# A change to a kernel

A Trainium2 kernel in raw Bass. Each change is traced through the code before it is run; then its result is given, and at the end why.

## The kernel

This version passes the check below. Parts that the changes do not touch are left out, as marked.

~~~python
import numpy as np
import concourse.bass as bass
from concourse import mybir
from contextlib import ExitStack
F32 = mybir.dt.float32
F32R = mybir.dt.float32r
BF16 = mybir.dt.bfloat16
U32 = mybir.dt.uint32
U16 = mybir.dt.uint16
F16 = mybir.dt.float16
ALU = mybir.AluOpType
ACT = mybir.ActivationFunctionType
AX_X = mybir.AxisListType.X
P = 128
# ... lines 15 to 21 left out
ONES = 49152.0
# ... lines 23 to 29 left out
def due(window, slot, slots, items, first, span=1):
    for back in range(-1, BACK + 1):
        k = slot + slots * back - first
        if 0 <= k < span and 0 <= window - back < items:
            yield Item(window - back), k
def after_first(steps):
    return [(item, k) for item, k in steps if item.n]
# ... lines 37 to 40 left out
    at = 0
    for _ in first:
# ... lines 43 to 45 left out
    for _ in second:
        pass
class Bounds:
    COLUMNS = 5
    def __init__(self, nc, stack, w1, w2, b1, g1, be1):
        def sb(name, shape, dt=F32):
            return stack.enter_context(nc.sbuf_tensor(name, shape, dt))
        def sem(name):
            return stack.enter_context(nc.semaphore(name))
        self.w1, self.w2 = (w.rearrange("r (c n) -> (r c) n", n=512) for w in (w1, w2))
        self.pairs = w2.shape[0] // (2 * P)
        self.mixed_w2 = nc.dram_tensor("mixed_w2", [P, self.pairs, 7, 256], F32, kind="Internal").ap()
        b1_cols, norm_cols = b1.shape[1], g1.shape[0] // P
# ... lines 59 to 72 left out
        self.wo_loaded = sem("wo_loaded")
        self.rows = nc.dram_tensor("scan_rows", [P, self.COLUMNS], F32, kind="Internal").ap()
# ... lines 75 to 77 left out
        self.loaded = [sem(f"scan_loaded{n}") for n in range(2)]
        self.seen = sem("scan_seen")
        self.mixed = sem("w2_mixed")
# ... lines 81 to 91 left out
def attention(nc, stack, xT, cT, weights, biases, ctx_rows, stored, load_wo, load_first, load_second, bounds):
    B, D, S = xT.shape
    KT = D // P
    GROUPS = HEADS // 4
# ... lines 96 to 98 left out
    SLOTS = 12 * GROUPS
# ... lines 100 to 110 left out
    LIN = 48
    OUT = LIN + 4
    MAX_AT = LIN + 25
# ... lines 114 to 122 left out
    V_READY = UNITS.index(("v", QT - 1)) + 1
    FIRST_LOADS = LIN + 4 * UNITS.index(("v", QT - 1)) + 5 - SLOTS
    SECOND_LOADS = FIRST_LOADS + 14
    SCAN_LOAD = 40
    SCAN_LOOK = SLOTS + 2
# ... lines 128 to 133 stand in the diff
    NMAX = len(MAX_UNITS)
    ST_UNITS = [((0, 0),), ((1, 0), (3, 3 * P)), ((2, 0),)]
    ST_WIDTH = [4 * P, 4 * P, 2 * P]
    KINDS = ("c", "x")
    WEIGHTS = ("v", "k", "q")
    FIRST_TURN = [(w, j) for j in range(KT) for w in "vc"]
    FIRST_SPLITS = {LIN + 1: "k", LIN + 5: "q"}
    FIRST_X_SPLIT = LIN + 6
    FIRST_STEPS = 16
    RANGE_STEPS = 7
    RANGE_VALUE = 5
    SHARED_MOVES = {(0, 0): range(1, 12, 2), (0, 1): range(1, 12, 2), (B - 1, 2): range(2, 12, 3),
                    (B - 1, 3): range(2, 12, 3)}
    NCHUNK = 2 * KT
    CONSTS = 7 + 3 + 3 + 2
    PROBS = 4
    def sem(name):
# ... lines 151 to 157 stand in the diff
        sb("feed_own", [P, 16384 + 12288 + 12288 + 8320 + 8192 + 2048], mybir.dt.uint8)
        acts = sb("acts", [P, 2, 2, 2, KT, S], F16)
        raw = {"c": sb("raw_c", [P, KT, S], F32), "x": sb("raw_x", [P, KT, S], F32)}
        W = {w: sb(f"w{w}", [P, 2, KT, D], F16) for w in WEIGHTS}
        stage = sb("stage", [P, 2, 2, 2, S], F16)
        scan = sb("scan", [P, KT, D], F32)
        scan_rows = scan[:, 0:2, :].rearrange("p i n -> p (i n)")[:, 0:Bounds.COLUMNS * P]
        heads_at = sb("heads", [P, GROUPS, 2, 4, S], F16)
        heads = [heads_at[:, (t + 2) % GROUPS, :, :, :] for t in range(GROUPS)]
        probs = sb("probs", [P, PROBS, S], F32)
# ... lines 168 to 175 left out
        identb = sb("identb", [P, P], BF16)
        mask_q = sb("mask_q", [P, S], BF16)
        mask_q0 = sb("mask_q0", [P, P], BF16)
        mask_k = sb("mask_k", [P, 2, P], BF16)
# ... lines 180 to 186 stand in the diff
        weight_least = sb("weight_least", [P, 2], F32)
        weight_scale = sb("weight_scale", [P, 2, 2], F32)
        weight_units = sb("weight_units", [P, 2], F32)
        tops = sb("tops", [P, 2], F32)
# ... lines 191 to 199 left out
        exp_scale = sb("exp_scale", [P, 3], F32)
        value_scale = sb("value_scale", [P, B], F32)
        lin_ps = held.enter_context(nc.psum_tensor("lin_ps", [P, 2, 512], F32))
        max_ps = held.enter_context(nc.psum_tensor("max_ps", [P, 2, 512], F32))
# ... lines 204 to 210 stand in the diff
    const_loaded = sem("const_loaded")
    first_rows = sem("first_rows")
    zero_stored = sem("zero_stored")
# ... lines 214 to 221 stand in the diff
    raw_loaded = {k: [sem(f"raw_loaded_{k}{j}") for j in range(KT)] for k in KINDS}
    top_seen = sem("top_seen")
    top_ready = sem("top_ready")
    top_spread = sem("top_spread")
# ... lines 226 to 249 left out
    def ranged(item, step):
        if item.n == 0:
            return first_step, 2 * FIRST_STEPS
# ... lines 253 to 261 left out
    def sync(sp):
        def load(kind, item, j):
            src = {"c": cT, "x": xT}[kind][item.n, j * P:(j + 1) * P, :]
            sp.dma_start(raw[kind][:, j, :], src).then_inc(raw_loaded[kind][j], 16)
        def load_weight(w, j):
            sp.dma_start(first[:, WEIGHTS.index(w), j, :], weights[w][j * P:(j + 1) * P, :]
                         ).then_inc(first_loaded[w][j], 16)
# ... lines 269 to 272 left out
        for i, w in enumerate("kq"):
            sp.dma_start(bias[:, i, :], biases[w]).then_inc(const_loaded, 16)
        for j in range(KT):
            load_weight("k", j)
# ... lines 277 to 289 stand in the diff
        for src, at in bounds.small_at:
            sp.dma_start(bounds.small[:, at], src).then_inc(bounds.small_loaded, 16)
        for window in range(B + BACK):
            for s in range(SLOTS):
                for t in range(GROUPS):
                    for item, _ in due(window, s, SLOTS, B, CTX_STORE + 12 * t):
                        f = t * 4 * (HD + 1)
                        dst = ctx_rows[item.n * S:(item.n + 1) * S, f:f + 4 * (HD + 1)]
# ... lines 298 to 300 left out
                        sp.dma_start(dst, src).then_inc(stored[t % 2], 16)
                for item, _ in due(window, s, SLOTS, B, ZERO_ROW):
                    for i in range(2):
                        wait_for(sp, stored[i], 16 * GROUPS // 2, item, 16 * GROUPS // 2)
                    if item.n == 0:
                        sp.wait_ge(zero_stored, 16)
                    sp.dma_start(ctx_rows[item.n * S:item.n * S + 1, :], zero_row[:, :]).then_inc(first_rows, 16)
                for item, _ in due(window, s, SLOTS, B, SCAN_LOAD):
                    for n, src in enumerate(bounds.tiles(item.n)):
# ... lines 310 to 312 left out
                        sp.dma_start(scan[:, n, :], src).then_inc(bounds.loaded[n], 16)
                for item, _ in due(window, s, SLOTS, B, MIX_STORE):
                    if item.n < bounds.pairs:
                        blocks = scan[:, :, :].rearrange("p i (h n) -> p (i h) n", n=256)
                        wait_for(sp, bounds.mixed, 5, item, 5)
# ... lines 318 to 326 stand in the diff
                    sp.wait_ge(bounds.spread, 16)
                    sp.dma_start(scan_rows, bounds.rows.rearrange("p c -> (p c)").rearrange("(a n) -> a n", a=1)
                                 .to_broadcast([P, bounds.COLUMNS * P])).then_inc(bounds.gathered, 16)
                for kind in KINDS:
                    for j in range(KT):
                        for item, _ in after_first(due(window, s, SLOTS, B, LOAD[kind][j])):
# ... lines 333 to 342 left out
                if (window, s) == (B, FIRST_LOADS):
                    for i in range(2):
                        sp.wait_ge(stored[i], 16 * GROUPS // 2)
# ... lines 346 to 349 left out
                for item, _ in after_first(due(window, s, SLOTS, B, SPREAD)):
                    wait_for(sp, top_ready, 1, item, 0)
                    sp.dma_start(top_rows, top[:, :]).then_inc(top_spread, 16)
                for item, _ in after_first(due(window, s, SLOTS, B, GATHER)):
                    wait_for(sp, top_spread, 16, item, 0)
                    wait_for(sp, range_step, RANGE_STEPS, item, 1 - 2 * RANGE_STEPS)
                    if item.n == 1:
                        sp.wait_ge(first_step, 2 * FIRST_STEPS)
                    sp.dma_start(gathered[:, 0:P, :].rearrange("p r k -> p (r k)"),
                                 top_rows.rearrange("p k -> (p k)").rearrange("(a n) -> a n", a=1)
                                 .to_broadcast([P, 2 * P])).then_inc(top_gathered, 16)
                for t in range(GROUPS):
                    for item, _ in due(window, s, SLOTS, B, ROW_AT + 12 * t):
                        wait_for(sp, rows_ready, GROUPS, item, t + 1)
                        both = heads[t][96:98, 0, :, :].rearrange("p h (q a n) -> p (h q) a n", a=P // 32, n=32)
                        for a in range(P // 32):
                            sp.dma_start(both[:, :, a, :], rows[32 * a:32 * a + 32, t % 2, :]
# ... lines 367 to 383 stand in the diff
        pool.affine_select(out=mask_q[:, S - P:S], in_=zeros, compare_op=ALU.is_gt, fill=MASKED,
                           base=0, pattern=[[-1, P]], channel_multiplier=1).then_inc(consts, 1)
        pool.affine_select(out=mask_q0[:, :], in_=zeros, compare_op=ALU.is_gt, fill=MASKED,
                           base=0, pattern=[[-1, P]], channel_multiplier=1).then_inc(consts, 1)
        for tile, n in ((mask_k, 2), (mask_k0, 1)):
# ... lines 389 to 397 stand in the diff
                    w = ST_WIDTH[k % 3]
                    wait_for(pool, ph_done, SLOTS, item, k + 1)
                    wait_for(pool, pv_done, SLOTS, item, k + 1 - 4)
                    pool.tensor_tensor(prob_lo[:, k % 4, 0:w], probs[:, k % PROBS, 0:w],
                                       prob_hi[:, k % 4, 0:w], ALU.subtract).then_inc(pl_done, 1)
                for n, (out, in0, op, in1) in enumerate(((4, 0, ALU.add, 1), (5, 2, ALU.add, 3), (6, 1, ALU.add, 2),
                                                         (0, 0, ALU.subtract, 2), (3, 3, ALU.subtract, 1))):
                    for item, _ in due(window, s, SLOTS, B, MIX + 3 * n):
# ... lines 406 to 408 left out
                        if n == 0:
                            for i in range(SCANS):
                                wait_for(pool, bounds.loaded[i], 16, item, 16)
                        if n == 3:
                            wait_for(pool, bounds.seen, 1, item, 1)
# ... lines 414 to 418 left out
    def scalar(act):
        def split(item, kind, j):
            wait_for(act, raw_loaded[kind][j], 16, item, 16)
            act.wait_ge(*ranged(item, 3))
            act.activation(act_part(item, kind, 0)[:, j, :], raw[kind][:, j, :], ACT.Copy,
                           scale=inverse[:, item.n % 3, KINDS.index(kind):KINDS.index(kind) + 1]).then_inc(hi_done, 1)
        def split_weight(w, j):
            i, column = (1, 0) if w == "q" else (0, "kv".index(w))
            act.wait_ge(first_loaded[w][j], 16)
            act.wait_ge(first_step, FIRST_STEPS * i + 10)
            act.activation(W[w][:, 0, j, :], first[:, WEIGHTS.index(w), j, :], ACT.Copy,
                           scale=weight_scale[:, i, column:column + 1]).then_inc(w_hi, 1)
        def split_first_c(j):
            act.wait_ge(raw_loaded["c"][j], 16)
# ... lines 433 to 438 stand in the diff
            else:
                split_weight(w, j)
        for window in range(B + BACK):
            for s in range(SLOTS):
                if SLOTS * window + s in FIRST_SPLITS:
                    for j in range(KT):
                        split_weight(FIRST_SPLITS[SLOTS * window + s], j)
# ... lines 446 to 448 left out
                for n, (kind, t) in enumerate(UNITS):
                    for item, _ in due(window, s, SLOTS, B, OUT + 4 * n):
                        wait_for(act, lin_step, SLOTS, item, 4 * n + 4)
                        if kind == "v":
                            wait_for(act, pv_done, SLOTS, item, 1 - SLOTS)
                            act.activation(V[:, item.parity, t, :, HD + 1:2 * HD + 1],
                                           lin_ps[:, n % 2, :].rearrange("p (h d) -> p h d", d=HD), ACT.Copy
# ... lines 456 to 470 left out
                for kind in KINDS:
                    for j in range(KT):
                        for item, _ in after_first(due(window, s, SLOTS, B, HI_AT[kind][j])):
                            wait_for(act, lin_step, SLOTS, item, -SLOTS)
                            split(item, kind, j)
                for item, k in due(window, s, SLOTS, B, ST_AT + 1, SLOTS):
# ... lines 477 to 479 left out
                    act.activation(prob_hi[:, k % 4, 0:w], probs[:, k % PROBS, 0:w], ACT.Copy).then_inc(ph_done, 1)
                for item, k in due(window, s, SLOTS, B, ST_AT, SLOTS):
# ... lines 482 to 485 left out
                    act.activation(probs[:, k % PROBS, 0:w], st_ps[:, k % 2, 0:w], ACT.Exp, bias=PROB_BIAS,
                                   scale=exp_scale[:, at:at + 1]).then_inc(exp_done, 1)
                yield
    def vector(dve):
        def split(item, kind, j):
            i = KINDS.index(kind)
            wait_for(dve, hi_done, NCHUNK, item, chunk_of(kind, j) + 1)
            dve.scalar_tensor_tensor(out=act_part(item, kind, 1)[:, j, :], in0=raw[kind][:, j, :],
                                     scalar=inverse[:, item.n % 3, i:i + 1], in1=act_part(item, kind, 0)[:, j, :],
                                     op0=ALU.mult, op1=ALU.subtract).then_inc(lo_done, 1)
        def split_weight(w, j):
            i, column = (1, 0) if w == "q" else (0, "kv".index(w))
            dve.wait_ge(w_hi, WEIGHTS.index(w) * KT + j + 1)
            dve.scalar_tensor_tensor(out=W[w][:, 1, j, :], in0=first[:, WEIGHTS.index(w), j, :],
                                     scalar=weight_scale[:, i, column:column + 1], in1=W[w][:, 0, j, :],
                                     op0=ALU.mult, op1=ALU.subtract).then_inc(w_lo, 1)
        def first_look(i, column, half, loaded, tile):
            for one in loaded:
                dve.wait_ge(one, 16)
            dve.tensor_reduce(first_part[:, i, column, half:half + 1],
                              tile[:, 2 * half:2 * half + 2, :].rearrange("p i n -> p (i n)"), AX_X, ALU.max,
                              apply_absolute_value=True).then_inc(first_seen[i], 1)
        def first_bias(i):
            dve.wait_ge(const_loaded, 32)
            dve.tensor_reduce(first_part[:, i, 2, 0:1], bias[:, i, :], AX_X, ALU.max,
                              apply_absolute_value=True).then_inc(first_seen[i], 1)
# ... lines 512 to 524 stand in the diff
            dve.wait_ge(first_step, base + 4)
            dve.reciprocal(weight_least[:, i:i + 1], weight_top[:, i, 0:1]).then_inc(first_step, 1)
            dve.tensor_scalar(weight_power[:, i, :].bitcast(U32), weight_top[:, i, :].bitcast(U32), EXPONENT, None,
                              ALU.bitwise_and).then_inc(first_step, 1)
            dve.wait_ge(first_step, base + 5)
            dve.tensor_tensor(gathered[:, P, i:i + 1], bias_part[:, i:i + 1], weight_least[:, i:i + 1], ALU.mult
                              ).then_inc(first_step, 1)
            dve.wait_ge(first_step, base + 6)
            dve.reciprocal(weight_scale[:, i, :], weight_power[:, i, :]).then_inc(first_step, 1)
            dve.wait_ge(first_step, base + 7)
            dve.tensor_tensor(tops[:, i:i + 1], seen[:, 0:1], gathered[:, P, i:i + 1], ALU.max
                              ).then_inc(first_step, 1)
            dve.wait_ge(first_step, base + 8)
            dve.tensor_tensor(weight_scale[:, i, :], weight_scale[:, i, :], weight_units[:, :], ALU.mult
                              ).then_inc(first_step, 1)
            dve.wait_ge(first_step, base + 9)
            dve.tensor_scalar(power[:, 0, i:i + 1].bitcast(U32), tops[:, i:i + 1].bitcast(U32), EXPONENT, None,
                              ALU.bitwise_and).then_inc(first_step, 1)
            dve.wait_ge(first_step, base + 10)
            dve.tensor_scalar(scaled_bias[:, i, :], bias[:, i, :], weight_scale[:, i, 0:1], None, ALU.mult
                              ).then_inc(first_step, 1)
            dve.wait_ge(first_step, base + 11)
            dve.reciprocal(inverse[:, 0, i:i + 1], power[:, 0, i:i + 1]).then_inc(first_step, 1)
            dve.wait_ge(first_step, base + 13)
            dve.tensor_scalar(act_bias[:, 0, i, :], scaled_bias[:, i, :], inverse[:, 0, i:i + 1], None, ALU.mult
                              ).then_inc(first_step, 1)
            if i == 0:
                dve.tensor_scalar(value_unit[:, :], weight_power[:, 0, 1:2], 1.0 / VALUE_TOP, None, ALU.mult
                                  ).then_inc(first_step, 1)
                dve.wait_ge(first_step, base + 15)
                dve.tensor_tensor(value_scale[:, 0:1], power[:, 0, 0:1], value_unit[:, :], ALU.mult
                                  ).then_inc(first_step, 1)
            else:
                dve.scalar_tensor_tensor(out=exp_unit[:, :], in0=weight_power[:, 0, 0:1],
                                         scalar=SCALE / HEAD_TOP ** 2, in1=weight_power[:, 1, 0:1],
                                         op0=ALU.mult, op1=ALU.mult).then_inc(first_step, 1)
                dve.wait_ge(first_step, base + 15)
                dve.scalar_tensor_tensor(out=exp_scale[:, 0:1], in0=power[:, 0, 0:1], scalar=exp_unit[:, :],
                                         in1=power[:, 0, 1:2], op0=ALU.mult, op1=ALU.mult).then_inc(first_step, 1)
        def ranges(item):
            base, at = RANGE_STEPS * (item.n - 1), item.n % 3
            wait_for(dve, top_gathered, 16, item, 0)
            if item.n == 1:
                dve.wait_ge(first_step, 2 * FIRST_STEPS)
            dve.tensor_reduce(tops[:, :], gathered[:, :, :].rearrange("p r k -> p k r"), AX_X, ALU.max
                              ).then_inc(range_step, 1)
            dve.wait_ge(range_step, base + 1)
            dve.tensor_scalar(power[:, at, :].bitcast(U32), tops[:, :].bitcast(U32), EXPONENT, None, ALU.bitwise_and
                              ).then_inc(range_step, 1)
            dve.wait_ge(range_step, base + 2)
# ... lines 575 to 579 left out
            dve.wait_ge(range_step, base + 3)
# ... lines 581 to 583 left out
        def scales(dve):
            w1, w2, b1, norm, wo = (bounds.top[:, n:n + 1] for n in range(5))
# ... lines 586 to 589 left out
            dve.tensor_scalar(value[:, 4:5], wo, 1e-12, None, ALU.max).then_inc(bounds.step, 1)
# ... lines 591 to 618 left out
        dve.memset(first_part[:, :, :, :], 0.0).then_inc(first_cleared, 1)
        dve.memset(weight_units[:, 0:1], HEAD_TOP).then_inc(first_cleared, 1)
        dve.memset(weight_units[:, 1:2], VALUE_TOP).then_inc(first_cleared, 1)
        dve.memset(bounds.top[:, 0:SCANS], 0.0).then_inc(bounds.cleared, 1)
        dve.wait_ge(first_cleared, 3)
        for half in range(2):
            first_look(0, 3, half, first_loaded["v"][2 * half:2 * half + 2], first[:, 0, :, :])
            first_look(0, 0, half, raw_loaded["c"][2 * half:2 * half + 2], raw["c"])
        for i in range(2):
            first_bias(i)
# ... lines 629 to 651 stand in the diff
                if (window, s) == (0, SLOTS - 1):
                    dve.wait_ge(bounds.small_loaded, 16 * len(bounds.small_at))
# ... lines 654 to 664 stand in the diff
                    dve.tensor_reduce(bounds.part[:, :], scan[:, 0:SCANS, :].rearrange("p i n -> p (i n)"), AX_X, ALU.max,
                                      apply_absolute_value=True).then_inc(bounds.seen, 1)
                    wait_for(dve, bounds.seen, 1, item, 1)
# ... lines 668 to 674 stand in the diff
                if (window, s) == (B, SCAN_LOOK - SLOTS + 10):
                    dve.wait_ge(bounds.gathered, 16)
                    dve.tensor_reduce(bounds.top[:, :], scan_rows.rearrange("p (r c) -> p c r", c=bounds.COLUMNS), AX_X,
                                      ALU.max).then_inc(bounds.kept, 1)
                for h in range(HEADS):
                    t, i = h // 4, h % 4
                    o = o_ps[:, h % 2, 0:QT * VW].rearrange("p (q w) -> p q w", w=VW)
                    for item, _ in due(window, s, SLOTS, B, PV_AT + 3 * h + 3):
                        wait_for(dve, pv_done, SLOTS, item, 3 * h + 3)
                        if i == 0:
                            wait_for(dve, stored[t % 2], 32, item, 16 * (t // 2))
                            if t == 0 and item.n == 0:
                                dve.wait_ge(zero_stored, 16)
                        dve.tensor_reduce(octx[:, t % 2, :, i, :], o.rearrange("p q (c d) -> p q d c", c=2),
                                          AX_X, ALU.add).then_inc(o_out, 1)
                for t in range(GROUPS):
                    for item, _ in due(window, s, SLOTS, B, ROW_AT + 12 * t):
# ... lines 692 to 695 left out
                        dve.tensor_scalar(hi, by_head, -1.0 / ONES, None, ALU.mult).then_inc(neg_step, 1)
                        wait_for(dve, neg_step, 2 * GROUPS, item, 2 * t + 1)
                        dve.scalar_tensor_tensor(out=lo, in0=by_head, scalar=-1.0 / ONES, in1=hi,
# ... lines 699 to 704 left out
                for kind in KINDS:
                    for half in range(2):
                        for item, _ in after_first(due(window, s, SLOTS, B, LOOK[kind][half])):
                            for j in (2 * half, 2 * half + 1):
                                wait_for(dve, raw_loaded[kind][j], 16, item, 16)
                            wait_for(dve, top_ready, 1, item, -1)
                            dve.tensor_reduce(top_parts[:, KINDS.index(kind), half:half + 1],
                                              raw[kind][:, 2 * half:2 * half + 2, :].rearrange("p i n -> p (i n)"),
                                              AX_X, ALU.max, apply_absolute_value=True).then_inc(top_seen, 1)
                for item, _ in after_first(due(window, s, SLOTS, B, TOPS)):
                    wait_for(dve, top_seen, 4, item, 0)
                    wait_for(dve, top_spread, 16, item, -16)
                    dve.tensor_reduce(top[:, :], top_parts[:, :, :], AX_X, ALU.max).then_inc(top_ready, 1)
                for item, _ in after_first(due(window, s, SLOTS, B, RANGE)):
                    ranges(item)
                for kind in KINDS:
                    for j in range(KT):
                        for item, _ in after_first(due(window, s, SLOTS, B, LO_AT[kind][j])):
# ... lines 723 to 740 left out
                for t in range(GROUPS):
                    for item, k in due(window, s, SLOTS, B, MAX_AT + 12 * t, 12):
                        if k < NMAX:
# ... lines 744 to 749 left out
                            scores = max_ps[:, (MAX_AT + 12 * t + k) % 2, 0:len(hs) * w]
                            scores = scores.rearrange("p (h n) -> p h n", n=w)
                            if q == 0:
                                dve.tensor_reduce(maxima[:, t % 2, 0, :], scores, AX_X, ALU.max
# ... lines 754 to 763 left out
    def tensor(pe):
        def scores_for_max(item, t, k):
# ... lines 766 to 768 left out
            if item.n == 0 and (t, k) == (0, 0):
                pe.wait_ge(consts, CONSTS)
# ... lines 771 to 774 left out
            for a, i in enumerate(hs):
                last = pe.matmul(max_ps[:, bank, a * w:(a + 1) * w], heads[t][0:96, 0, i, q * P:(q + 1) * P],
                                 heads[t][0:96, 1, i, 0:w], start=(a == 0), stop=(q > 0 and a == len(hs) - 1),
                                 skip_group_check=True)
            if q == 0:
                last = pe.matmul(max_ps[:, bank, :].rearrange("p (h n) -> p h n", n=P), identb[:, :],
                                 mask_q0[:, :].unsqueeze(1).to_broadcast([P, 4, P]), start=False, stop=True,
                                 skip_group_check=True)
            last.then_inc(max_done, 1)
        def linear(window, s):
            for n, (kind, t) in enumerate(UNITS):
                for item, j in due(window, s, SLOTS, B, LIN + 4 * n, 4):
# ... lines 787 to 790 left out
                    if first_item and t == 0:
                        pe.wait_ge(w_lo, KT * WEIGHTS.index(kind) + j + 1)
# ... lines 793 to 809 left out
        def transposed_scores(window, s):
            for item, k in due(window, s, SLOTS, B, ST_AT, SLOTS):
# ... lines 812 to 815 left out
                for m, (kt, at) in enumerate(ST_UNITS[c]):
                    w = S - kt * P
                    pe.matmul(st_ps[:, k % 2, at:at + w], heads[t][0:98, 1, i, kt * P:(kt + 1) * P],
# ... lines 819 to 839 left out
        def masks(window, s):
            for item, k in due(window, s, SLOTS, B, ST_AT, SLOTS):
                unit = ST_UNITS[k % 3]
                tiles = st_ps[:, k % 2, :].rearrange("p (c n) -> p c n", n=P)[:, 0:KT:unit[-1][1] // P or KT, :]
# ... lines 844 to 851 stand in the diff
                masks(window, s)
                values(window, s)
                yield
    programs = Programs(sync, gpsimd, scalar, vector, tensor)
# ... lines 856 to 879 left out
class Early:
    def __init__(self, nc, stack, d):
        self.RAW, self.U = 6, 2
        with ExitStack() as place:
            def sb(name, shape, dt=F32):
                return place.enter_context(nc.sbuf_tensor(name, shape, dt))
            sb("at_Wo", [P, 8192], mybir.dt.uint8)
            self.wo_raw = sb("wo_raw", [P, d // P, d])
            self.vec = {v: sb("vec_" + v, [P, d]) for v in FIRST_VECTORS + FRONT_VECTORS + BACK_VECTORS}
            self.raw = sb("raw2", [P, self.RAW, d])
            self.o_in = sb("o_in", [P, self.U, d + d // 32])
            self.x_in = sb("x_in", [P, self.U, d])
        self.stored = [stack.enter_context(nc.semaphore(f"stored{i}")) for i in range(2)]
        self.raw_loaded = [stack.enter_context(nc.semaphore(f"w_loaded{i}")) for i in range(self.RAW)]
        self.o_loaded = [stack.enter_context(nc.semaphore(f"o_loaded{u}")) for u in range(self.U)]
        self.x_loaded = stack.enter_context(nc.semaphore("x_loaded"))
        self.columns_loaded = stack.enter_context(nc.semaphore("columns_loaded"))
        self.first_loaded = stack.enter_context(nc.semaphore("bo_loaded"))
        self.front_loaded = stack.enter_context(nc.semaphore("front_loaded"))
        self.back_loaded = stack.enter_context(nc.semaphore("back_loaded"))
    def load_blocks(self, sp, u, rows, loaded, f=32):
        for b in range(P // 32):
            src = rows.rearrange("(a t) (j b f) -> b t j a f", t=32, f=f, b=P // 32)[b]
            dst = self.o_in[32 * b:32 * b + 32, u, 0:16 * f].rearrange("t (j a f) -> t j a f", f=f, a=P // 32)
            sp.dma_start(dst, src).then_inc(loaded[u], 16)
    def load_tokens(self, sp, ctx_rows, x):
# ... lines 906 to 914 stand in the diff
        self.load_blocks(sp, 1, ctx_rows[P:2 * P, :], self.o_loaded, 33)
        for tile, src in columns:
            sp.dma_start(tile[:, :], src).then_inc(self.columns_loaded, 16)
    def load_vectors(self, sp, vectors, names, loaded):
        for v in names:
            src = vectors[v].rearrange("(a n) -> a n", a=1)
            sp.dma_start(self.vec[v][:, :], src.to_broadcast([P, src.shape[1]])).then_inc(loaded, 16)
# ... lines 922 to 924 left out
def feed(nc, stack, vectors, ctx_rows, x, w1, w2, b1c, bvc, early, out, bounds, before):
    N, D = x.shape
    FF = w1.shape[1]
    KT, FT = D // P, FF // P
    U = early.U
    T = U * P
    CHUNKS = N // T
    SLOTS = FT
# ... lines 933 to 951 left out
    RAW = early.RAW
# ... lines 953 to 958 left out
    def sem(name):
        return stack.enter_context(nc.semaphore(name))
    raw, o_in, x_in, vec = early.raw, early.o_in, early.x_in, early.vec
    raw_loaded, o_loaded, x_loaded = early.raw_loaded, early.o_loaded, early.x_loaded
    front_loaded, back_loaded = early.front_loaded, early.back_loaded
    x1_rows = nc.dram_tensor("x1_rows", [T, D], F32, kind="Internal").ap()
    with ExitStack() as held:
        def sb(name, shape, dt=F32):
            return held.enter_context(nc.sbuf_tensor(name, shape, dt))
        def skip(name, nbytes):
            sb(name, [P, nbytes], mybir.dt.uint8)
        Wo = sb("Wo", [P, 2, KT, D], F16)
# ... lines 971 to 996 left out
        front = held.enter_context(nc.psum_tensor("front", [P, 2, 512], F32))
        h_ps = held.enter_context(nc.psum_tensor("h_ps", [P, 2, 512], F32))
        acc = held.enter_context(nc.psum_tensor("acc", [P, 4, 512], F32))
# ... lines 1000 to 1002 left out
    w_lo = sem("w_lo")
# ... lines 1004 to 1040 left out
        at, end = (2 * PRODUCTS * (g // PRODUCTS) + g % PRODUCTS for g in (2 * c, 2 * c + 1))
# ... lines 1042 to 1069 left out
    def weights_due(window, slot, behind=0):
# ... lines 1071 to 1085 left out
    def sync(sp):
        def token_rows(a, item):
            return a[item.n * T:(item.n + 1) * T, :]
        for n in range(KT):
            if n == 0:
                for n in range(FIRST):
                    sp.dma_start(raw_slot(n), chunks[n][0]).then_inc(raw_loaded[n], 16)
            yield
        for window in range(CHUNKS + BACK):
            for s in range(SLOTS):
                for item, _ in after_first(due(window, s, SLOTS, CHUNKS, LOAD)):
# ... lines 1097 to 1099 left out
                    for i in range(2):
                        sp.wait_ge(early.stored[i], before.row_stores * (item.n // 2 + 1))
# ... lines 1102 to 1120 left out
                if (window, s) == (0, 0):
                    for n in range(FIRST, RAW):
                        sp.dma_start(raw_slot(n), chunks[n][0]).then_inc(raw_loaded[n], 16)
                for n in weights_due(window, s, 1):
                    if n + RAW < len(chunks):
                        sp.wait_ge(w_lo, n + 1)
                        sp.dma_start(raw_slot(n), chunks[n + RAW][0]).then_inc(raw_loaded[n % RAW], 16)
# ... lines 1128 to 1134 left out
        for _ in range(KT):
            yield
        for window in range(CHUNKS + BACK):
# ... lines 1138 to 1165 left out
    def scalar(act):
        for j in range(KT):
            act.wait_ge(bounds.wo_loaded, 16 * KT)
            act.wait_ge(bounds.ready, 2)
            act.activation(Wo[:, 0, j, :], early.wo_raw[:, j, :], ACT.Copy, scale=scale_wo).then_inc(wo_hi, 1)
# ... lines 1171 to 1174 left out
        for window in range(CHUNKS + BACK):
            for s in range(SLOTS):
                for kind, at in ((0, OTR), (1, X1_TURN)):
                    for u in range(U):
                        for item in turn_items(window, s, kind, at + (1 + 2 * u, u)[kind]):
# ... lines 1180 to 1193 left out
                            act.activation(both[:, 0, :, :], block_turned[:, :, :], ACT.Copy).then_inc(turned_hi, 1)
                if (window, s) == (0, OTR + 1):
                    act.wait_ge(early.columns_loaded, 32)
# ... lines 1197 to 1199 left out
                for n in weights_due(window, s):
                    act.wait_ge(raw_loaded[n % RAW], 16 * (n // RAW + 1))
# ... lines 1202 to 1207 left out
                    act.activation(part_of(n, 0), raw_of(n), ACT.Copy, scale=weight_scale[n]).then_inc(w_hi, 1)
# ... lines 1209 to 1233 left out
    def vector(dve):
# ... lines 1235 to 1266 left out
        def normalise(norm, item, tiles, first=0):
# ... lines 1268 to 1272 left out
        for window in range(CHUNKS + BACK):
            for s in range(SLOTS):
                if (window, s) == (0, OTR):
                    dve.wait_ge(*before.v_read)
                if (window, s) == (0, BV_AT + 1):
                    dve.wait_ge(early.first_loaded, 16)
                    dve.wait_ge(early.columns_loaded, 32)
# ... lines 1280 to 1292 left out
                for u in range(U):
                    for item, _ in due(window, s, SLOTS, CHUNKS, SHARE + 2 * u):
                        wait_for(dve, early.o_loaded[u], 64, item, 64)
# ... lines 1296 to 1398 left out
                for n in weights_due(window, s):
                    dve.wait_ge(w_hi, n + 1)
                    dve.scalar_tensor_tensor(out=part_of(n, 1), in0=raw_of(n), scalar=weight_scale[n],
                                             in1=part_of(n, 0), op0=ALU.mult, op1=ALU.subtract
                                             ).then_inc(w_lo, 1)
                yield
    def tensor(pe):
        for _ in range(KT):
            yield
        for window in range(CHUNKS + BACK):
            for s in range(SLOTS):
                if (window, s) == (0, BV_AT):
                    pe.wait_ge(bv_spread, 1)
                    pe.wait_ge(bounds.wo_loaded, 16 * KT)
                    pe.wait_ge(*before.lin_read)
                    for j in range(KT):
                        last = pe.matmul(front[:, 1, :], bv_wide[:, j, :], early.wo_raw[:, j, :],
                                         start=(j == 0), stop=(j == KT - 1))
                    last.then_inc(bv_done, 1)
                for u in range(U):
                    for item, _ in due(window, s, SLOTS, CHUNKS, PROJ + u):
# ... lines 1420 to 1425 left out
                        for j in range(KT):
                            for m, (aa, aw) in enumerate(((0, 0), (0, 1), (1, 0))):
                                last = pe.matmul(front[:, u, :], turned[:, item.parity, aa, j, u * P:(u + 1) * P],
                                                 Wo[:, aw, j, :], start=(j == 0 and m == 0),
                                                 stop=(j == KT - 1 and m == 2))
                        last.then_inc(proj_done, 1)
                for item, f in due(window, s, SLOTS, CHUNKS, FFN1, FT):
                    if f == 0:
                        wait_for(pe, turned_lo, 2 * U, item, 2 * U)
                    if item.n == 0:
                        pe.wait_ge(w_lo, w1_chunks(f))
# ... lines 1437 to 1445 left out
                for item, k in due(window, s, SLOTS, CHUNKS, FFN2, FT):
                    p, half = k // 2, k % 2
                    if p == 0:
                        wait_for(pe, y_part, 6, item, (4, 6)[half] - 6)
                        if item.n == 0:
                            pe.wait_ge(*(before.st_read, before.o_read)[half])
                    if item.n == 0 and half == 0:
                        pe.wait_ge(w_lo, w2_chunks(p))
                    if half == 0:
                        wait_for(pe, h_lo, PAIRS, item, p + 1)
                    for n in HALVES[half]:
# ... lines 1457 to 1461 left out
                if window == 0 and s in FILL:
# ... lines 1463 to 1467 left out
                    for _ in range(FILL[s]):
                        pe.matmul(front[:, 0, :], Wo[:, 0, 0, 0:P], Wo[:, 0, 0, :], start=True, stop=True)
                yield
    return Programs(sync, gpsimd, scalar, vector, tensor)
INPUTS = ["xT", "cT", "x", "Wq", "Wk", "Wv", "Wo", "W1", "W2", "bq", "bk", "bv", "b1",
# ... lines 1473 to 1475 left out
def build(nc, a, out):
    tokens, d = a["x"].shape
    ctx_rows = nc.dram_tensor("ctx_rows", [tokens, d + d // 32], F32, kind="Internal").ap()
    vectors = {v: a[v] for v in FIRST_VECTORS + FRONT_VECTORS + BACK_VECTORS}
    with ExitStack() as stack:
        bounds = Bounds(nc, stack, a["W1"], a["W2"], a["b1"], a["g1"], a["be1"])
        b1c = stack.enter_context(nc.sbuf_tensor("b1c", list(a["b1"].shape), F32))
        bvc = stack.enter_context(nc.sbuf_tensor("bvc", list(a["bv"].shape), F32))
# ... lines 1484 to 1490 stand in the diff
        block = stack.enter_context(nc.Block())
        @block.sync
        def _(sp):
            side_by_side(one.sync(sp), two.sync(sp), one.full_slots + FEED_AFTER, FEED_PACE)
# ... lines 1495 to 1506 left out
def kernel(**inputs):
# ... lines 1508 to 1514 left out
    b, s, d = x.shape
    w = {n: given("L0_xattn_" + n) for n in ("Wq", "Wk", "Wv", "Wo", "W1", "W2", "bq", "bk", "bv", "bo", "b1", "b2",
                                             "ln1_g", "ln1_b", "ln2_g", "ln2_b")}
    layout = {"xT": x.transpose(0, 2, 1), "cT": ctx.transpose(0, 2, 1), "x": x.reshape(b * s, d),
              "Wq": w["Wq"], "Wk": w["Wk"], "Wv": w["Wv"], "Wo": w["Wo"], "W1": w["W1"], "W2": w["W2"],
# ... lines 1520 to 1523 left out
    for name in INPUTS:
        arrays["in_" + name] = np.ascontiguousarray(layout[name])
        args[name] = nc.dram_tensor("in_" + name, arrays["in_" + name].shape, F32, kind="ExternalInput").ap()
    out = nc.dram_tensor("out", [b * s, d], F32, kind="ExternalOutput").ap()
# ... lines 1528 to 1530 left out
~~~

## The check

Each version is built for the chip and then run in the instruction-level simulator with its race detector on. The run must end, and the outputs must be finite and agree with the reference within bounds. A version can fail by a data race, a semaphore race, a deadlock, NaN or inf, wrong values, a read of memory that it has not written, or a refusal by the build. The simulator fills memory that was never written with NaN and refuses most reads of bytes that still belong to an earlier tile. The race detector takes semaphore waits and drains, with what follows from them, as order. Queue order serves between TensorE's matmuls and transposes, except in the row-tile case below; on another engine it does not order a compute instruction's write after an earlier compute instruction's read, whatever the distance. It also counts as data races, when nothing orders them, two engines on one PSUM bank and 32-partition quadrant, reads included; two matmuls from different row tiles of one tiling mode into one bank and quadrant; and two Pool instructions in which different Q7 cores both read or both write the same 16 partitions, the cores being counted from each operand's start partition. A wait on an engine's compute instruction covers its earlier compute instructions. Most reads of SBUF or PSUM bytes last written under another tensor's name are refused, padding included.

## Change 1, to the kernel above

~~~diff
--- before.py
+++ after.py
@@ -128,6 +128,8 @@
     MIX = SLOTS - 2
     MIX_STORE = SLOTS + 27
     SCANS = 2
+    WO_LOAD = 35
+    WO_WINDOWS = range(B // 2 + 1, B // 2 + 1 + KT)
     SCALE_STEPS = range(SCAN_LOOK - SLOTS + 12, SCAN_LOOK - SLOTS + 22, 2)
     MAX_UNITS = [(0, (0, 1, 2, 3)), (1, (0, 1)), (1, (2, 3)), (2, (0,)), (2, (1,)), (2, (2,)), (2, (3,)),
                  (3, (0,)), (3, (1,)), (3, (2,)), (3, (3,))]
@@ -151,7 +153,6 @@
         return stack.enter_context(nc.semaphore(name))
     with ExitStack() as place:
         first = place.enter_context(nc.sbuf_tensor("first", [P, len(WEIGHTS), KT, D], F32))
-        first_rows_in = place.enter_context(nc.sbuf_tensor("first_rows_in", [P, 2, P, 4], F32))
     with ExitStack() as held:
         def sb(name, shape, dt):
             return held.enter_context(nc.sbuf_tensor(name, shape, dt))
@@ -180,7 +181,8 @@
         mask_k0 = sb("mask_k0", [P, 1, P], BF16)
         first_part = sb("first_part", [P, 2, 4, 2], F32)
         first_top = sb("first_top", [P, 2, 4], F32)
-        first_range = sb("first_range", [P, 2, 4], F32)
+        first_met = sb("first_met", [P, 2], F32)
+        act_warm = sb("act_warm", [P, 1], F32)
         bias_part = sb("bias_part", [P, 2], F32)
         weight_top = sb("weight_top", [P, 2, 2], F32)
         weight_power = sb("weight_power", [P, 2, 2], F32)
@@ -204,7 +206,6 @@
         st_ps = held.enter_context(nc.psum_tensor("st_ps", [P, 2, 512], F32))
         o_ps = held.enter_context(nc.psum_tensor("o_ps", [P, 2, 512], F32))
         misc_end = sb("misc_end", [P, 32], mybir.dt.uint8)
-    first_out = nc.dram_tensor("first_out", [2, P, 4], F32, kind="Internal").ap()
     zero_row = nc.dram_tensor("zero_row", [1, D + D // 32], F32, kind="Internal").ap()
     top_rows = nc.dram_tensor("top_rows", [P, 2], F32, kind="Internal").ap()
     consts = sem("consts")
@@ -214,8 +215,9 @@
     first_loaded = {w: [sem(f"first_loaded_{w}{j}") for j in range(KT)] for w in WEIGHTS}
     first_cleared = sem("first_cleared")
     first_seen = [sem(f"first_seen{i}") for i in range(2)]
-    first_spread = [sem(f"first_spread{i}") for i in range(2)]
-    first_gathered = [sem(f"first_gathered{i}") for i in range(2)]
+    first_eye = sem("first_eye")
+    first_turned = sem("first_turned")
+    first_spread = sem("first_spread")
     first_step = sem("first_step")
     w_hi = sem("head_w_hi")
     w_lo = sem("head_w_lo")
@@ -277,13 +279,6 @@
         for j in range(KT):
             load("x", start, j)
             load_weight("q", j)
-        for i in range(2):
-            sp.wait_ge(first_step, FIRST_STEPS * i + 1)
-            sp.dma_start(first_out[i], first_top[:, i, :]).then_inc(first_spread[i], 16)
-            sp.wait_ge(first_spread[i], 16)
-            sp.dma_start(first_rows_in[:, i, :, :].rearrange("p r c -> p (r c)"),
-                         first_out[i].rearrange("p c -> (p c)").rearrange("(a n) -> a n", a=1).to_broadcast([P, 4 * P])
-                         ).then_inc(first_gathered[i], 16)
         sp.wait_ge(consts, 3)
         sp.dma_start(zero_row, octx[0:1, 0, :, :, :].rearrange("p q h d -> p (q h d)")
                      ).then_inc(zero_stored, 16)
@@ -318,9 +313,10 @@
                         for at, src in ((slice(0, 2), blocks[:, 0:4:3, :]), (slice(2, 4), blocks[:, 1:3, :]),
                                         (slice(4, 7), blocks[:, 4:7, :])):
                             sp.dma_start(bounds.mixed_w2[:, item.n, at, :], src).then_inc(bounds.mix_stored, 16)
-                if (window, s) == (1, 23):
-                    sp.wait_ge(w_lo, len(WEIGHTS) * KT)
-                    load_wo(sp)
+                if window in WO_WINDOWS and s == WO_LOAD:
+                    if window == WO_WINDOWS[0]:
+                        sp.wait_ge(w_lo, len(WEIGHTS) * KT)
+                    load_wo(sp, window - WO_WINDOWS[0])
                 if (window, s) == (B, SCAN_LOOK - SLOTS + 2):
                     sp.wait_ge(bounds.kept, B)
                     sp.dma_start(bounds.rows, bounds.top[:, :]).then_inc(bounds.spread, 16)
@@ -367,17 +363,19 @@
                                          ).then_inc(rows_loaded[t % 2], 16)
                 yield
     def gpsimd(pool):
+        pool.memset(probs[:, 1, 0:P], 0.0).then_inc(first_eye, 1)
+        pool.wait_ge(first_eye, 1)
+        pool.affine_select(out=probs[:, 0, 0:P], in_=probs[:, 1, 0:P], compare_op=ALU.not_equal, fill=1.0,
+                           base=0, pattern=[[-1, P]], channel_multiplier=1).then_inc(first_eye, 1)
         zeros = octx[:, 1, :, :, :].rearrange("p q h d -> p (q h d)")[:, 0:P // 2].bitcast(BF16)
         pool.memset(octx[0:1, 0, :, :, :].rearrange("p q h d -> p (q h d)"), 0.0).then_inc(consts, 1)
         pool.wait_ge(consts, 1)
         pool.memset(octx[0:1, 0, :, :, HD], 1.0).then_inc(consts, 1)
         pool.memset(octx[:, 1, :, :, :].rearrange("p q h d -> p (q h d)")[:, 0:P // 2], 0.0).then_inc(consts, 1)
         pool.wait_ge(consts, 3)
-        pool.memset(heads_at[96:98, :, 1, :, :], ONES).then_inc(consts, 1)
-        pool.wait_ge(consts, 4)
         pool.memset(V[:, :, :, :, HD], 0.0).then_inc(consts, 1)
         pool.memset(V[:, :, :, :, 2 * HD + 1], 1.0).then_inc(consts, 1)
-        pool.wait_ge(consts, 6)
+        pool.wait_ge(consts, 5)
         pool.affine_select(out=identb[:, :], in_=zeros, compare_op=ALU.not_equal, fill=1.0,
                            base=0, pattern=[[-1, P]], channel_multiplier=1).then_inc(consts, 1)
         pool.memset(mask_q[:, 0:S - P], 0.0).then_inc(consts, 1)
@@ -389,9 +387,11 @@
             for i in range(n):
                 pool.affine_select(out=tile[:, i, :], in_=zeros, compare_op=ALU.is_gt, fill=MASKED,
                                    base=0, pattern=[[1, P]], channel_multiplier=-1).then_inc(consts, 1)
-        pool.wait_ge(consts, CONSTS - 2)
+        pool.wait_ge(consts, CONSTS - 3)
         pool.memset(mask_q0[0:1, 0:1], 0.0).then_inc(consts, 1)
         pool.memset(mask_k0[0:1, :, 0:1], 0.0).then_inc(consts, 1)
+        pool.memset(heads_at[96:98, :, 1, :, :], ONES).then_inc(consts, 1)
+        pool.wait_ge(consts, CONSTS)
         for window in range(B + BACK):
             for s in range(SLOTS):
                 for item, k in due(window, s, SLOTS, B, ST_AT, SLOTS):
@@ -433,6 +433,8 @@
             act.wait_ge(first_step, FIRST_STEPS)
             act.activation(acts[:, 0, 0, 0, j, :], raw["c"][:, j, :], ACT.Copy, scale=inverse[:, 0, 0:1]
                            ).then_inc(hi_done, 1)
+        act.wait_ge(first_cleared, 3)
+        act.activation(act_warm[:, :], weight_units[:, 0:1], ACT.Copy)
         for w, j in FIRST_TURN:
             if w == "c":
                 split_first_c(j)
@@ -512,13 +514,13 @@
         def first_join(i, looks):
             dve.wait_ge(first_seen[i], looks)
             dve.tensor_reduce(first_top[:, i, :], first_part[:, i, :, :], AX_X, ALU.max).then_inc(first_step, 1)
+        def first_meet(i):
+            dve.wait_ge(first_turned, i + 1)
+            dve.tensor_reduce(first_met[0:4, i:i + 1], max_ps[0:4, i, 0:P], AX_X, ALU.max).then_inc(first_step, 1)
         def first_ranges(i):
             base = FIRST_STEPS * i
-            seen = first_range[:, i, :]
-            dve.wait_ge(first_gathered[i], 16)
-            dve.tensor_reduce(seen, first_rows_in[:, i, :, :].rearrange("p r c -> p c r"), AX_X, ALU.max
-                              ).then_inc(first_step, 1)
-            dve.wait_ge(first_step, base + 2)
+            seen = st_ps[:, i, 0:4]
+            dve.wait_ge(first_spread, i + 1)
             dve.tensor_scalar(bias_part[:, i:i + 1], seen[:, 2:3], 1e-9, 1.0 / D, ALU.add, ALU.mult
                               ).then_inc(first_step, 1)
             dve.tensor_scalar(weight_top[:, i, :], seen[:, 1:4:2], 1e-12, None, ALU.max).then_inc(first_step, 1)
@@ -629,23 +631,29 @@
         for half in range(2):
             first_look(0, 1, half, first_loaded["k"][2 * half:2 * half + 2], first[:, 1, :, :])
         first_join(0, 7)
-        for half in range(2):
-            first_look(1, 0, half, raw_loaded["x"][2 * half:2 * half + 2], raw["x"])
-            first_look(1, 1, half, first_loaded["q"][2 * half:2 * half + 2], first[:, 2, :, :])
+        first_look(1, 0, 0, raw_loaded["x"][0:2], raw["x"])
+        first_meet(0)
         first_ranges(0)
-        first_join(1, 5)
+        first_look(1, 1, 0, first_loaded["q"][0:2], first[:, 2, :, :])
         for w, j in FIRST_TURN:
             if w == "c":
                 split(Item(0), "c", j)
             else:
                 split_weight(w, j)
-        first_ranges(1)
+        first_look(1, 0, 1, raw_loaded["x"][2:4], raw["x"])
+        first_look(1, 1, 1, first_loaded["q"][2:4], first[:, 2, :, :])
+        first_join(1, 5)
         scale_steps = scales(dve)
         for window in range(B + BACK):
             for s in range(SLOTS):
                 if SLOTS * window + s in FIRST_SPLITS:
+                    w = FIRST_SPLITS[SLOTS * window + s]
+                    if w == "q":
+                        first_ranges(1)
                     for j in range(KT):
-                        split_weight(FIRST_SPLITS[SLOTS * window + s], j)
+                        split_weight(w, j)
+                        if (w, j) == ("k", 1):
+                            first_meet(1)
                 if SLOTS * window + s == FIRST_X_SPLIT:
                     for j in range(KT):
                         split(Item(0), "x", j)
@@ -654,11 +662,12 @@
                     for column, at in ((2, bounds.b1_part), (3, bounds.norm_part)):
                         dve.tensor_reduce(bounds.top[:, column:column + 1], bounds.small[:, at], AX_X, ALU.max,
                                           apply_absolute_value=True).then_inc(bounds.small_seen, 1)
-                if (window, s) == (1, SLOTS - 1):
+                if (window, s) == (WO_WINDOWS[-1] + 1, SLOTS - 1):
                     dve.wait_ge(bounds.wo_loaded, 16 * KT)
                     dve.tensor_reduce(bounds.top[:, 4:5], bounds.wo_tile[:, :, :].rearrange("p i n -> p (i n)"), AX_X,
                                       ALU.max, apply_absolute_value=True).then_inc(bounds.small_seen, 1)
-                for item, _ in due(window, s, SLOTS, B, SCAN_LOOK):
+                looks = [*due(window, s, SLOTS, 1, SCAN_LOOK + 12), *after_first(due(window, s, SLOTS, B, SCAN_LOOK))]
+                for item, _ in looks:
                     for n in range(SCANS):
                         wait_for(dve, bounds.loaded[n], 16, item, 16)
                     wait_for(dve, bounds.kept, 1, item, 0)
@@ -668,7 +677,7 @@
                     if item.n == 0:
                         dve.wait_ge(bounds.cleared, 1)
                         dve.wait_ge(bounds.small_seen, 2)
-                    if item.n == 2:
+                    if item.n == B - 1:
                         dve.wait_ge(bounds.small_seen, 3)
                     column = bounds.top[:, bounds.column(item.n):bounds.column(item.n) + 1]
                     dve.tensor_scalar(column, column, bounds.part[:, :], None, ALU.max).then_inc(bounds.kept, 1)
@@ -844,8 +853,20 @@
                 last = pe.matmul(tiles, identb[:, :], mask_k[:, 0:len(unit), :] if k % 3 else mask_k0[:, :, :],
                                  start=False, stop=True, skip_group_check=True)
                 last.then_inc(st_done, 1)
+        def spread_first(i):
+            eye = probs[:, 0, 0:P]
+            pe.wait_ge(first_step, FIRST_STEPS * i + 1)
+            if i == 0:
+                pe.wait_ge(first_eye, 2)
+            pe.matmul(max_ps[0:4, i, 0:P], first_top[:, i, :], eye, start=True, stop=True).then_inc(first_turned, 1)
+            pe.wait_ge(first_step, FIRST_STEPS * i + 2)
+            pe.matmul(st_ps[:, i, 0:4], first_met[0:4, i:i + 1].to_broadcast([4, P]), eye[0:4, 0:4],
+                      start=True, stop=True).then_inc(first_spread, 1)
+        spread_first(0)
         for window in range(B + BACK):
             for s in range(SLOTS):
+                if SLOTS * window + s == LIN + 4:
+                    spread_first(1)
                 linear(window, s)
                 maximum_scores(window, s)
                 transposed_scores(window, s)
@@ -906,9 +927,8 @@
         for u in range(self.U):
             self.load_blocks(sp, u, ctx_rows[u * P:(u + 1) * P, :], self.o_loaded, 33)
         sp.dma_start(self.x_in[:, :, :], x.rearrange("(u p) n -> p u n", p=P)).then_inc(self.x_loaded, 16)
-    def load_wo(self, sp, wo, loaded):
-        for j in range(wo.shape[0] // P):
-            sp.dma_start(self.wo_raw[:, j, :], wo[j * P:(j + 1) * P, :]).then_inc(loaded, 16)
+    def load_wo(self, sp, wo, loaded, j):
+        sp.dma_start(self.wo_raw[:, j, :], wo[j * P:(j + 1) * P, :]).then_inc(loaded, 16)
     def load_first(self, sp, ctx_rows):
         self.load_blocks(sp, 0, ctx_rows[0:P, :], self.o_loaded, 33)
     def load_second(self, sp, ctx_rows, columns):
@@ -1484,7 +1504,7 @@
         early = Early(nc, stack, d)
         bounds.wo_tile = early.wo_raw
         one = attention(nc, stack, a["xT"], a["cT"], {w: a["W" + w] for w in "vkq"}, {w: a["b" + w] for w in "kq"},
-                        ctx_rows, early.stored, lambda sp: early.load_wo(sp, a["Wo"], bounds.wo_loaded),
+                        ctx_rows, early.stored, lambda sp, j: early.load_wo(sp, a["Wo"], bounds.wo_loaded, j),
                         lambda sp: early.load_first(sp, ctx_rows),
                         lambda sp: early.load_second(sp, ctx_rows, ((b1c, a["b1"]), (bvc, a["bv"]))), bounds)
         two = feed(nc, stack, vectors, ctx_rows, a["x"], a["W1"], a["W2"], b1c, bvc, early, out, bounds, one)
~~~

### Trace

1. Hunks in order.
 - WO_LOAD/WO_WINDOWS: new constants.
 - `first_rows_in` (4096 bytes of scratch) removed.
 - `first_range` replaced by `first_met` and `act_warm`.
 - `first_out` removed.
 - Spread/gather semaphores replaced by `first_eye`, `first_turned`, `first_spread`.
 - Sync: the DRAM round trip is gone; Wo loads one row block per window at slot 35.
 - Pool: identity built in `probs`; `heads_at[96:98]` memset moved to the end; `consts` numbers shift.
 - ACT: warm-up activation.
 - DVE: `first_meet`; `first_ranges` reads `st_ps`; looks, join(1) and ranges(1) reordered; the Wo look and item 0's scan look later; the `small_seen` 3 wait moves to item B-1.
 - PE: `spread_first` into `max_ps` and `st_ps`.
 - Early: `load_wo` takes j.

2. Sizes. `D + D // 32` with 0:16*33 gives D=512, so KT=4. HEADS=16, GROUPS=4, SLOTS=48, LIN=48. `ST_WIDTH` gives S=512.

3. Arithmetic of the broadcast. The first matmul has lhsT `first_top[:, i, :]` [128,4] and rhs eye [128,128]; out is [4,128] in `max_ps[0:4, i, 0:P]`, the transpose. The DVE max over X gives `first_met[0:4, i]`. The second matmul has lhsT [4,128] broadcast and rhs eye[0:4,0:4]; out[m,n] = met[n], in `st_ps[:, i, 0:4]`. All operands are fp32, start in partition 0 and match in K. Outputs fit one bank. The stationary operand has a free step of 0; the Trainium skill takes later dims as plain element steps, so it can be encoded. Does `first_part` hold garbage in column 3 for i=1? `dve.memset(first_part[:, :, :, :], 0.0)` writes every column, so no NaN enters.

4. Identity. Pool writes zeros to `probs[:,1,0:P]` (first_eye 1), waits, and selects into `probs[:,0,0:P]` (2). PE waits 2. ACT overwrites probs slots 0 and 1 only at Exp, which reads `st_ps` written by later PE matmuls. The maximum scores start at slot 73 and score operands need the q heads, so spread_first(1), at slot 52, is earlier in PE's stream. A wait on the later matmul covers it, and Pool's reads precede first_eye 2. The overwrite is ordered.

5. first_step counts. join(0)=1, meet(0)=2, bias_part 3, weight_top 4, agreeing with `base + 4`; reciprocal 5 and weight_power 6; the i=0 branch ends on 16. join(1)=17 and meet(1)=18. PE waits 1, 2, 17, 18. Each matches, and DVE is the only incrementer printed. The deleted `base + 2` wait guarded `first_range`; `first_spread` i+1 now guards its replacement.

6. Looks. first_seen[0]: v2+c2+bias+k2 = 7. first_seen[1]: bias + x0 + q0 + x1 + q1 = 5, all before `first_join(1, 5)`. Good.

7. Could PE and DVE wait on each other? DVE at slot LIN+1=49 does k0 and k1, then `first_meet(1)`, needing first_turned 2. PE issues that at LIN+4=52. Before it, PE runs unit 0 (slots 48 to 51), v, which waits w_lo 1 to 4 and the c splits, all done in FIRST_TURN. Step 17 is already out. PE's second matmul needs 18, from that same meet. DVE's `first_ranges(1)` comes at slot 53, after spread 2. ACT's k split needs only step 10; its q split waits step 26, which DVE makes at 53 without ACT. No cycle.

8. PSUM banks. max_ps bank 0: DVE reads it in meet(0), and the next PE use is after scores begin at 73. Bank 1 is read in meet(1), and PE waits 18 right after. The st_ps reads run to the `tops` op (step base+8); PE's score matmuls follow q's linear, which waits w_lo above 8, and the q splits come after `first_ranges(1)` on DVE. So the reads precede later writes. `tops` has one PSUM input and one SBUF input, as VectorE requires. K=4 and K=128 matmuls into one bank are far apart and separated by waits.

9. consts. 3 octx memsets = 3; V 4, 5; `wait_ge(consts, 5)`; identb 6; mask_q 7, 8; mask_q0 9; mask_k and mask_k0 12; wait CONSTS-3 = 12; three memsets 15 = CONSTS. Q7 cores: the heads memset starts at partition 96, so core 0 writes a group that core 6 writes in other instructions. Ahead of it the wait at 12 covers every wide write; the two memsets between touch partition 0 by core 0. Behind it `pool.wait_ge(consts, CONSTS)` fences the loop. Readers of heads rows 96:98 index 1 come after `pe.wait_ge(consts, CONSTS)`.

10. Warm-up: it waits first_cleared 3, so weight_units is written. `act_warm` has no printed reader and no later writer.

11. Scan look of item 0 moves to slot 62; others stay at 50+48n. Pool's mix n=3 for item 0 at slot 55 waits `seen` 1, now made at 62. Does DVE up to 62 need Pool work between? Printed Pool work there is only mixing; prob_lo starts after ST_AT, past 73. MIX_STORE is slot 75; reload for item 1 is slot 88. Order of `kept` stays 0, 1, 2.

12. Wo. The first load waits w_lo 12, which frees `first` (24576 bytes over wo_raw's 8192 to 16384). Four DMAs make 64, and all waits ask 64. The look is in window B//2+5 at slot 47, while item B-1 waits small_seen 3 in window B, slot 2, so B//2+5 ≤ B-1, B ≥ 12, is needed; smaller B would hang DVE. B is not printed. SCANS=2 tiles per item over FF/128 + FF/128 tiles gives B = FF/128; the usual FF = 4D = 2048 gives B=16: loads in windows 9 to 12, look in 13, item 15 in window 16. `item.n < bounds.pairs` with pairs=8=B/2 agrees with starting at B//2+1. This is inference, not a printed line.

13. Sync with the round trip gone: the zero_row store still waits consts 3, whose first three increments are unchanged. Sync's removed waits protected only the removed DMAs. The small tensors shift by few bytes; feed's matching skips are left out.

14. Weighing: the riskiest new access is `st_ps`/`max_ps` reuse, closed by `pe.wait_ge(first_step, FIRST_STEPS * i + 2)` and the w_lo waits of the q linear. The remaining doubt is B in step 12 and hidden layout lines. A pass is forecast.

Verdict before the run: it passes the check (chance of passing: 80 in 100).

### Result

The version passed the check. It also gave the right result on a Trainium2 chip.

## Why change 1 passed

A near version failed with a data race:

~~~text
RaceCondition: Serialization hazard (Pool instruction with Q7 core 0 writing SBUF partitions 96-111 then Pool instruction with Q7 core 6 writing SBUF partitions 96-111): the earlier instruction is Pool instruction #22 and engine Pool is only synchronized with Pool instructions through #19 when the current instruction issues; two Q7 cores both reading, or both writing, the same 16 SBUF partitions at the same time can corrupt data and hang the Pool engine (seen on trn2 hardware). Make the Pool engine wait for the earlier instruction's completion before it issues the current one.
Earlier instruction:
[cut]
~~~

From that version to this one:

~~~diff
--- before.py
+++ after.py
@@ -392,4 +392,5 @@
         pool.memset(mask_k0[0:1, :, 0:1], 0.0).then_inc(consts, 1)
         pool.memset(heads_at[96:98, :, 1, :, :], ONES).then_inc(consts, 1)
+        pool.wait_ge(consts, CONSTS)
         for window in range(B + BACK):
             for s in range(SLOTS):
~~~

The easiest place to break was the moved `pool.memset(heads_at[96:98, :, 1, :, :], ONES)`, now the last set-up instruction on Pool. Its operand starts at partition 96, so Q7 core 0 writes the 96-111 group. A Pool instruction whose output starts at partition 0 and covers all 128 partitions writes that group with core 6.

The line that keeps it right is `pool.wait_ge(consts, CONSTS)` after the memset. CONSTS is 7+3+3+2 = 15 and the memset is the fifteenth increment, so no loop instruction issues before it has completed. The earlier wide writes are fenced by `pool.wait_ge(consts, CONSTS - 3)`.

The near version lacks only that last wait. Its message names core 0 then core 6, both writing 96-111, with Pool synchronized through #19 when the later one issues. #22 is the heads memset, and #19, three before it, is the `mask_k0` `affine_select`, the last that the CONSTS - 3 wait covers. The second instruction is cut off; likely it is the first wide write in the loop, a mix step or `prob_lo`.

The rule comes from the message. The Trainium skill's GPSIMD page agrees that consecutive Pool instructions are no barrier between cores. Before the change, the memset was followed by `pool.wait_ge(consts, 4)`, which protected it.

The trace in hindsight. Step 9 decided it: it names core 0 against core 6 and the closing wait.

Step 8 is false in "`tops` op (step base+8)": meet is base+2, bias_part +3, weight_top +4, the first reciprocal +5, weight_power +6, `gathered` +7, the second reciprocal +8, so `tops` is base+9. Its conclusion stands.

Step 12's inequality alone does not give "B ≥ 12": B = 11 gives 11//2+5 = 10 ≤ 10.

Step 7 takes unit 0 as v, step 11 takes ST_AT past 73, and step 12 takes B = 16; the deciding lines are left out. The pass settles that no hang follows from the Wo look's late window, and that the reuse of `st_ps` and `max_ps` drew no race; it does not confirm those values.

To carry over. When a Pool memset that starts at a nonzero partition is moved to the end of set-up, check for a wait on its completion before the next Pool instruction that reaches the same 16 partitions with another Q7 core.
